# A change to a kernel

A Trainium2 kernel in raw Bass. Each change is traced through the code before it is run; then its result is given, and at the end why.

## The inputs

From the reference program:

~~~python
kernel_name = 'mk_gnn_resnorm_d2_gnn_r64_40e1db'
~~~

The reference program's inputs, by name, type and shape:

~~~text
x: float32 [100000, 32]
src: int32 [25000]
dst: int32 [25000]
edge_attr_3: float32 [25000, 3]
edge_weight: float32 [25000]
edge_weight1: float32 [25000, 1]
L0_gnn_W1: float32 [96, 32]
L0_gnn_b1: float32 [32]
L0_gnn_W2: float32 [32, 32]
L0_gnn_b2: float32 [32]
L0_gnn_W3: float32 [32, 32]
L0_gnn_b3: float32 [32]
L0_gnn_W4: float32 [32, 32]
L0_gnn_b4: float32 [32]
L1_gnn_w1: float32 [1, 64]
L1_gnn_b1: float32 [64]
L1_gnn_w2: float32 [64, 384]
L1_gnn_b2: float32 [384]
~~~

## The kernel

This version passes the check below. Parts that the changes do not touch are left out, as marked.

~~~python
from contextlib import ExitStack
from math import sqrt
import concourse.bass as bass
from concourse import mybir
F32 = mybir.dt.float32
BF16 = mybir.dt.bfloat16
I32 = mybir.dt.int32
ALU = mybir.AluOpType
ACT = mybir.ActivationFunctionType
AX_X = mybir.AxisListType.X
P = 128
N, E, D = 100000, 25000, 32
J = 4
WIN = P * J
NW = -(-N // WIN)
NPAD = NW * WIN
NT = -(-E // P)
HT = NT // 2
QT = NT // 4
LO = 64
G = 4
NG = NT // G
NB = NW // G
BC = G * P
BURST, LINED = 8, 7
U = 7
NU = NT // U
UP = (U + 1) // 2
ROW = P + 8
PAD_NODE = N + P
OTHER = 1 << 17
FAR = float(1 << 40)
EPS = 1e-5
HID, RC = 64, 384
IN_RANGE = "a prefix sum of counts that add up to the number of rows"
assert NT == NW and NG * G == NT and NB == NG and 2 * HT == NT and NG % 7 == 0
assert PAD_NODE + NT * P - E <= NPAD <= OTHER and NPAD * P < 1 << 24
C_00 = 0.25
C_10 = sqrt(3.0 / 32.0)
C_11_0 = sqrt(1.0 / 32.0)
C_11_1 = sqrt(3.0 / 64.0)
C_11_2 = 0.375
def wait(eng, sem, value):
    if value > 0:
        eng.wait_ge(sem, value)
def act_copy(act, out, in_):
    return act.activation(out, in_, ACT.Copy)
class Count:
    def __init__(self, sem):
        self.sem, self.n = sem, 0
    def up(self, instruction):
        instruction.then_inc(self.sem, 1)
        self.n += 1
def staged(stages, n):
    for s in range(n + len(stages) - 1):
        for k in reversed(range(len(stages))):
            if stages[k] and 0 <= s - k < n:
                stages[k](s - k)
def gnn_kernel(nc, x, x_t, dst, src, ea, ew, ew1, w0, b0, rwc, rwb, out):
    def dram(name, shape):
        return nc.dram_tensor(name, shape, F32, kind="Internal").ap()
    def windows(a):
        return a.rearrange("(w p j) f -> p w (j f)", p=P, j=J)
    out_w = windows(out)
    x1_d = dram("x1_d", (NPAD, D))
    x1_w = windows(x1_d)
    ew_d = dram("ew_d", (NT, P))
    placed = [dram(f"placed{c}", (NT + 1, P, ROW)) for c in range(2)]
    with ExitStack() as ctx:
        def sb(name, shape, dt=F32):
            return ctx.enter_context(nc.sbuf_tensor(name, shape, dt))
        def scope():
            stack = ExitStack()
            return stack, lambda name, shape, dt=F32: stack.enter_context(nc.sbuf_tensor(name, shape, dt))
        def sem(name):
            return ctx.enter_context(nc.semaphore(name))
        def ring(make, name, n, *a):
            return [make(f"{name}{h}", *a) for h in range(n)]
        early, sb_e = scope()
        oh = sb_e("oh", [P, NT, NW], BF16)
        cnt_sb = sb_e("cnt_sb", [QT, 4, NW], BF16)
        cum = sb_e("cum", [LO + QT, 2, 2 * NW], BF16)
        pick = sb_e("pick", [LO + QT, QT], BF16)
        under = sb_e("under", [QT, LO + QT], BF16)
        upto = sb_e("upto", [QT, LO + QT], BF16)
        esel = sb_e("esel", [P, 2 * QT - 1], BF16)
        tot_sb = sb_e("tot_sb", [HT, 2, P])
        ubig = sb_e("ubig", [HT, 2, NW])
        lower = sb_e("lower", [P, P], BF16)
        every = sb_e("every", [P, P], BF16)
        ones = sb_e("ones", [HT, P])
        cmp_sb = sb_e("cmp_sb", [HT, 2, NT])
        startc = sb_e("startc", [HT, 2])
        start_ci = sb_e("start_ci", [HT, 2], I32)
        junk = ring(sb_e, "junk", 4, [P, NW])
        start_f = sb_e("start_f", [1, NW])
        start_i = sb_e("start_i", [1, NW], I32)
        vectors, sb_v = scope()
        relsq = sb_v("relsq", [P, NT, 3])
        rsum = sb_v("rsum", [P, NT])
        rnorm = sb_v("rnorm", [P, NT])
        rinv = sb_v("rinv", [P, NT])
        iota_i = sb_v("iota_i", [P, NW], I32)
        vectors.close()
        rw_raw = sb_e("rw_raw", [P, RC])
        rw_t = sb_e("rw_t", [P, 8, 8])
        rb_raw = sb_e("rb_raw", [P, RC])
        rb = sb_e("rb", [P, 16, 24])
        rb_h = sb_e("rb_h", [P, 16, 24], BF16)
        half = sb_e("half", [P, 1])
        piece = sb_e("piece", [P, 3])
        early.close()
        res = sb("res", [P, NW, P])
        rec = sb("rec", [P, NT, 8])
        src_i = sb("src_i", [P, NT], I32)
        jm = sb("jm", [P, NT, J])
        iota = sb("iota", [P, NW])
        w128 = sb("w128", [P, NW])
        wxb = sb("wxb", [P, 2, NT])
        wx_i = sb("wx_i", [1, 2, NT], I32)
        t0_i = sb("t0_i", [1, 2, NW], I32)
# ... lines 122 to 143 left out
        ordered, sb_o = scope()
        lined = ring(sb_o, "lined", LINED, [P, G, D])
        other_i = sb_o("other_i", [P, NT], I32)
        size = sb_o("size", [P, NT])
        near = sb_o("near", [P, NT])
        whole_i = sb_o("whole_i", [P, NT], I32)
        row_i = sb_o("row_i", [P, NT], I32)
        part_f = sb_o("part_f", [P, 2, NT])
        bit = sb_o("bit", [P, 2, NT])
        kqs = sb_o("kqs", [P, NT])
        wjs = sb_o("wjs", [P, NT, J])
        ordered.close()
        walks, sb_w = scope()
        pw = ring(sb_w, "pw", 6, [P, G, ROW])
        woh = ring(sb_w, "woh", 4, [P, G, P])
        xin = ring(sb_w, "xin", 4, [P, BC])
        scatters, sb1 = scope()
        key_i = sb1("key_i", [P, 2, NT], I32)
        pos_i = sb1("pos_i", [P, 2, NT], I32)
        wj = sb1("wj", [P, NT, J])
        p_i = sb1("p_i", [P, NT], I32)
        bit_i = sb1("bit_i", [P, 2, NT], I32)
        bit_f = sb1("bit_f", [P, 2, NT])
        other_f = sb1("other_f", [P, NT])
        pcol_i = sb1("pcol_i", [P, 1], I32)
        pcol = sb1("pcol", [P, 1])
        gat = sb1("gat", [P, NT, D])
        pay = ring(sb1, "pay", 4, [P, G, ROW])
        xt = ring(sb1, "xt", 2, [P, P])
        w_f = sb1("w_f", [P, 2, NT])
        kq_f = sb1("kq_f", [P, NT])
        j_f = sb1("j_f", [P, 2, NT])
        key_t = sb1("key_t", [P, 2, NT], I32)
        ew_c = sb1("ew_c", [P, NT])
        ew1_c = sb1("ew1_c", [P, NT])
        rel = sb1("rel", [P, NT, 3])
        pos_f = sb1("pos_f", [P, 2, NT])
        src_j = sb1("src_j", [P, NT], I32)
        zrow = sb1("zrow", [P, ROW])
        scatters.close()
        mlp, sb2 = scope()
        ewt = sb2("ewt", [HT, 2, P])
        src_n = sb2("src_n", [P, NT], I32)
        j_i = sb2("j_i", [P, NT], I32)
        j_n = sb2("j_n", [P, NT])
        hid = [ring(sb2, f"hid{n}_", 2, [P, BC]) for n in range(4)]
        hx = ring(sb2, "hx", 2, [P, BC])
        both = ring(sb2, "both", 2, [P, BC])
        ysq = ring(sb2, "ysq", 2, [P, BC])
        ssq = ring(sb2, "ssq", 2, [P, 2 * G * J])
        vps = sb2("vps", [P, 2 * G * J])
        newt = sb2("newt", [P, 2 * G * J])
        root = ring(sb2, "root", 2, [P, 2 * G * J])
        mlp.close()
        walks.close()
        layer_1, sb3 = scope()
        gat1 = ring(sb3, "gat1", 3, [P, U, D])
        arow = ring(sb3, "arow", 2, [P, UP * P])
        ht = ring(sb3, "ht", 2, [P, UP * P])
        rsb = sb3("rsb", [P, U, 16, 24])
        feat5 = ring(sb3, "feat5", 2, [P, U, 8, 5])
        fd = ring(sb3, "fd", 2, [P, U, 2, 8])
        fk = ring(sb3, "fk", 2, [P, U, 3, 2, 8])
        dprod = sb3("dprod", [P, U, 8, 3])
        kp = sb3("kp", [P, 2, U, 8, 3])
        prod = ring(sb3, "prod", 2, [P, U, 16, 40])
        rq = sb3("rq", [P, U, 8, 3])
        msg = sb3("msg", [P, U, D])
        rest = sb3("rest", [P, U, D])
        mean = sb3("mean", [P, U])
        msgc = sb3("msgc", [P, U, D])
        pay1 = ring(sb3, "pay1", 2, [P, U, P])
        oh1 = ring(sb3, "oh1", 2, [P, U, P])
        layer_1.close()
        pw4 = ring(sb, "pw4", 6, [P, G, ROW])
        kr4 = ring(sb, "kr4", 3, [P, G])
        away4 = ring(sb, "away4", 2, [P, G, P])
        oh4 = ring(sb, "oh4", 3, [P, G, P])
        sq4 = ring(sb, "sq4", 3, [P, BC])
        out4 = ring(sb, "out4", 3, [P, BC])
        ssq4 = ring(sb, "ssq4", 2, [P, 4 * G * J])
        root4 = ring(sb, "root4", 2, [P, 4 * G * J])
        vps4 = sb("vps4", [P, 4 * G * J])
        newt4 = sb("newt4", [P, 4 * G * J])
        psum = [ctx.enter_context(nc.psum_tensor(f"bank{n}", [P, 512], F32)) for n in range(8)]
        s_key, s_eld, s_wld, s_dummy = sem("s_key"), sem("s_eld"), sem("s_wld"), sem("s_dummy")
        s_iota, s_zero, s_fill, s_const = sem("s_iota"), sem("s_zero"), sem("s_fill"), sem("s_const")
        s_rsum, s_norm, s_rec, s_wj = sem("s_rsum"), sem("s_norm"), sem("s_rec"), sem("s_wj")
        s_dve = sem("s_dve")
        s_oh, s_cnt, s_cnt_sb, s_tot, s_tot_sb = sem("s_oh"), sem("s_cnt"), sem("s_cnt_sb"), sem("s_tot"), sem("s_tot_sb")
        s_start, s_low, s_base, s_base_sb, s_cmp, s_wx, s_step = sem("s_start"), sem("s_low"), sem("s_base"), sem("s_base_sb"), sem("s_cmp"), sem("s_wx"), sem("s_step")
        s_rank, s_pos, s_pos_i = sem("s_rank"), sem("s_pos"), sem("s_pos_i")
        s_split, s_rt, s_sel, s_dist, s_tile, s_perm = sem("s_split"), sem("s_rt"), sem("s_sel"), sem("s_dist"), sem("s_tile"), sem("s_perm")
        s_begin, s_past, s_size = sem("s_begin"), sem("s_past"), sem("s_size")
        s_other, s_order = sem("s_other"), sem("s_order")
        s_lined, s_gat = ring(sem, "s_lined", LINED + 1), sem("s_gat")
        s_turned, s_xt, s_proj, s_pay, s_meta = sem("s_turned"), sem("s_xt"), sem("s_proj"), sem("s_pay"), sem("s_meta")
        s_store, s_place = ring(sem, "s_store", 4), ring(sem, "s_place", 4)
        s_pw, s_xin, s_woh, s_wmm, s_add = ring(sem, "s_pw", 6), ring(sem, "s_xin", 4), sem("s_woh"), sem("s_wmm"), sem("s_add")
        s_res, s_back, s_kr = sem("s_res"), sem("s_back"), sem("s_kr")
        s_apart, s_away, s_hot = sem("s_apart"), sem("s_away"), sem("s_hot")
        s_ewt, s_ewt_sb, s_ewd = sem("s_ewt"), sem("s_ewt_sb"), sem("s_ewd")
        m_mm = ring(sem, "m_mm", 5)
        m_act = ring(sem, "m_act", 4)
        m_sum, m_hx, m_sq, m_ssq, m_root, m_x1 = sem("m_sum"), sem("m_hx"), sem("m_sq"), sem("m_ssq"), sem("m_root"), sem("m_x1")
        m_st, s_rw, s_rwld, s_spare = sem("m_st"), sem("s_rw"), sem("s_rwld"), sem("s_spare")
        c_gat, c_arow, c_pst, c_away, c_oh = ring(sem, "c_gat", 3), ring(sem, "c_arow", 2), ring(sem, "c_pst", 2), sem("c_away"), sem("c_oh")
        c_feat, c_kp, c_fk, c_ht, c_r, c_rsb = sem("c_feat"), sem("c_kp"), sem("c_fk"), sem("c_ht"), sem("c_r"), sem("c_rsb")
        c_prod, c_sum, c_scal, c_pay, c_mm, c_msg = sem("c_prod"), sem("c_sum"), sem("c_scal"), sem("c_pay"), sem("c_mm"), sem("c_msg")
        z_pw, z_kr, z_away, z_oh, z_mm = ring(sem, "z_pw", 6), sem("z_kr"), sem("z_away"), sem("z_oh"), sem("z_mm")
        z_y, z_sq, z_ssq, z_root, z_out = sem("z_y"), sem("z_sq"), sem("z_ssq"), sem("z_root"), sem("z_out")
        z_st = ring(sem, "z_st", 3)
        S_FIRST, S_EXTRA, D_EXTRA, D_FIRST = (NG * n for n in range(4))
        def pw_landed(i):
            return sum(16 * G if m // NG in (0, 3) else 16 for m in range(i % 6, i + 1, 6))
        def freed(eng, n):
            if n <= D_FIRST:
                wait(eng, s_wmm, n)
            else:
                wait(eng, m_mm[0], n - D_FIRST)
        LATE = 2
        ORDER = [(0, q) for q in range(NG - LATE)] + [(1, q) for q in range(LATE)]
        ORDER += [(0, q) for q in range(NG - LATE, NG)] + [(1, q) for q in range(LATE, NG)]
        BOTH = NG + LATE
        def at(c, q):
            return ORDER.index((c, q))
        def groups_of(c, h, i=2 * NG):
            return len([m for m in range(h, i, 4) if ORDER[m][0] == c])
        def slot_free(eng, i):
            if i >= 4:
                c = ORDER[i - 4][0]
                eng.wait_ge((s_store, s_place)[c][i % 4], (16, 16 * G)[c] * groups_of(c, i % 4, i))
        def all_stored(eng):
            for h in range(4):
                eng.wait_ge(s_store[h], 16 * groups_of(0, h))
        def all_placed(eng):
            for h in range(4):
                eng.wait_ge(s_place[h], 16 * G * groups_of(1, h))
        def added(i):
            return G * min(max(i - S_EXTRA, 0), 2 * NG)
        ADDED = added(D_FIRST)
        def batch(b):
            return res[:, G * b:G * b + G, :]
        def flat(b):
            return batch(b).rearrange("p w c -> p (w c)")
        def nodes(a):
            return a.rearrange("p (n f) -> p n f", f=D)
        def rows(b):
            return batch(b).rearrange("p w (j f) -> p (w j) f", f=D)
        def wins(a):
            return a.rearrange("p (w c) -> p w c", w=G)
        def quarter(bank, k):
            return psum[bank][:, P * k:P * k + P]
        def pair_of(n):
            return psum[n // 2 % 4][:, 0:2 * NW]
        def column(n):
            return pair_of(n)[:, NW * (n % 2):NW * (n % 2) + NW]
        def start_of(m):
            return psum[m // 2][0:LO + QT, NW * (m % 2):NW * (m % 2) + NW]
        def first_rows(sp, to, c, b, landed):
            _, tiles = nc.values_load_multi_w_load_instructions(
                t0_i[0:1, c, G * b:G * b + G], engines=[mybir.EngineType.SP], min_val=0, max_val=NT,
                skip_runtime_bounds_check_because=IN_RANGE)
            for k in range(G):
                sp.dma_start(to[:, k, :], placed[c][bass.ds(tiles[k], 1)].rearrange("t p r -> p (t r)")).then_inc(landed, 16)
        AHEAD, COUNTS, RANKS = 5, 3, 2
        HEAD = -(-(NU - AHEAD) // COUNTS)
        RANKED = HEAD + 1 + -(-NG // RANKS)
        FIRSTS, FIRST_FROM, EXTRAS = 2, 2, 2
        EXTRA_FROM = FIRST_FROM + -(-NG // FIRSTS)
        WALKED = EXTRA_FROM + -(-NG // EXTRAS) + 2
        def count_steps(q):
            return range(min(AHEAD + COUNTS * q, NU), min(AHEAD + COUNTS * (q + 1), NU))
        def rank_groups(q):
            return [NG + g for g in range(max(RANKS * (q - HEAD - 1), 0), min(max(RANKS * (q - HEAD), 0), NG))]
        def first_steps(q):
            return range(min(FIRSTS * max(q - FIRST_FROM, 0), NG), min(FIRSTS * max(q + 1 - FIRST_FROM, 0), NG))
        def extra_steps(q):
            return range(min(EXTRAS * max(q - EXTRA_FROM, 0), NG), min(EXTRAS * max(q + 1 - EXTRA_FROM, 0), NG))
        assert RANKED < NG and first_steps(EXTRA_FROM - 1).stop == NG and extra_steps(WALKED - 1).stop == NG
        WALK = (4, 5, 0, 1, 2, 3)
        BANK = [(0, 1), (2, 2), (3, 3), (4, 4)]
        HELD = [-1, 0, 0, 0]
        BACK = (5, 6, 7)
        RADIAL = (0, 1, 2, 7)
        block = ctx.enter_context(nc.Block())
        @block.sync
        def _(sp):
            sp.dma_start(key_i[:, 0, :], src).then_inc(s_key, 16)
            sp.dma_start(key_i[:, 1, :], dst).then_inc(s_key, 16)
            sp.dma_start(ew1_c[:, :], ew1).then_inc(s_eld, 16)
            sp.dma_start(ew_c[:, :], ew).then_inc(s_eld, 16)
            sp.dma_start(rel[:, :, :], ea).then_inc(s_eld, 16)
            sp.dma_start(wsl[:, :, :], w0).then_inc(s_wld, 16)
            sp.dma_start(bias[:, :], b0).then_inc(s_wld, 16)
            for h in range(2):
                sp.dma_start(rwc_sb[HID * h:HID * h + HID, :], rwc).then_inc(s_wld, 16)
            sp.wait_ge(s_zero, 1)
            for c in range(2):
                sp.dma_start(placed[c][NT], zrow[:, :]).then_inc(s_dummy, 16)
            def load_x(n):
                b = n % NB
                sp.dma_start(wins(xin[n % 4][:, :]), x_t[G * b:G * b + G].rearrange("w p q -> p w q")).then_inc(s_xin[n % 4], 16)
            sp.wait_ge(s_rec, 1)
            for h in range(2):
                sp.dma_start(rw_raw[HID * h:HID * h + HID, :], rwb[0:HID, :]).then_inc(s_rwld, 16)
                sp.dma_start(rb_raw[HID * h:HID * h + HID, :], rwb[HID:HID + 1, :].partition_broadcast(HID)).then_inc(s_rwld, 16)
            for q in range(NG):
                i = at(0, q)
                sp.wait_ge(s_pay, i + 1)
                sp.wait_ge(s_meta, i + 1)
                sp.dma_start(placed[0][G * q:G * q + G].rearrange("t p r -> p t r"), pay[i % 4][:, :, :]).then_inc(s_store[i % 4], 16)
            all_stored(sp)
            sp.wait_ge(s_step, 1)
            sp.wait_ge(s_dummy, 32)
            for b in range(NB):
                if b < 4:
                    load_x(b)
                freed(sp, b - 5)
                first_rows(sp, pw[b % 6], 0, b, s_pw[b % 6])
            def load_extra(i, c):
                g = i % NG
                freed(sp, i - 5)
                wait(sp, s_back, i - 5 - D_EXTRA)
                sp.dma_start(pw[i % 6][:, :, :], placed[c][G * g:G * g + G].rearrange("t p r -> p t r")).then_inc(s_pw[i % 6], 16)
            for i in range(S_EXTRA, S_EXTRA + NG):
                load_extra(i, 0)
            all_placed(sp)
            for i in range(D_EXTRA, D_EXTRA + NG):
                load_extra(i, 1)
            for b in range(NB):
                i = D_FIRST + b
                freed(sp, i - 5)
                wait(sp, s_back, min(i - 5 - D_EXTRA, NG))
                first_rows(sp, pw[i % 6], 1, b, s_pw[i % 6])
                if b >= 5:
                    wait(sp, m_hx, b - 8)
                    load_x(NB + b - 5)
            for b in range(NB - 5, NB):
                wait(sp, m_hx, b - 3)
                load_x(NB + b)
            sp.wait_ge(s_ewt_sb, 1)
            sp.dma_start(ew_d.rearrange("(h r) q -> r h q", h=2), ewt[:, :, :]).then_inc(s_ewd, 16)
            sp.wait_ge(m_x1, NB)
            sp.wait_ge(s_ewd, 16)
            def load_weights(g):
                h = g % 2
                wait(sp, c_ht, g - 1)
                for o in range(2):
                    n = (U + 1 - o) // 2
                    sp.dma_start(arow[h][HID * o:HID * o + HID, 0:P * n].rearrange("p (t q) -> p t q", t=n),
                                 ew_d[U * g + o:U * g + U:2, :].partition_broadcast(HID)).then_inc(c_arow[h], 16)
            def store_3(g):
                h = g % 2
                sp.wait_ge(c_pay, g + 1)
                sp.dma_start(placed[1][U * g:U * g + U, :, 0:P].rearrange("t p r -> p t r"), pay1[h][:, :, :]).then_inc(c_pst[h], 16)
            load_weights(0)
            for g in range(NU + 2):
                if g + 1 < NU:
                    load_weights(g + 1)
                if g >= 2:
                    store_3(g - 2)
            for h in range(2):
                sp.wait_ge(c_pst[h], 16 * len(range(h, NU, 2)))
            sp.wait_ge(c_mm, NU)
            for b in range(NB):
                wait(sp, z_mm, b - 5)
                first_rows(sp, pw4[b % 6], 1, b, z_pw[b % 6])
            for h in range(3):
                sp.wait_ge(z_st[h], 16 * len(range(h, NB, 3)))
        @block.gpsimd
        def _(pool):
            pool.iota(iota_i[:, :], [[1, NW]], base=0, channel_multiplier=0).then_inc(s_iota, 1)
            pool.iota(pcol_i[:, :], [[0, 1]], base=0, channel_multiplier=1).then_inc(s_iota, 1)
            pool.wait_ge(s_key, 32)
            def gather(t):
                pool.indirect_dma_start(gat[:, t, :], None, x,
                                        bass.IndirectOffsetOnAxis(ap=key_i[:, 0, t:t + 1], axis=0)).then_inc(s_gat, 16)
            def gather_lined(i):
                wait(pool, s_turned, at(0, i - LINED) + 1 if i >= LINED else 0)
                for k in range(G):
                    t = G * i + k
                    pool.indirect_dma_start(lined[i % LINED][:, k, :], None, x,
                                            bass.IndirectOffsetOnAxis(ap=other_i[:, t:t + 1], axis=0)).then_inc(s_lined[i % (LINED + 1)], 16)
            def place(q):
                i = at(1, q)
                pool.wait_ge(s_pos_i, NG + q + 1)
                pool.wait_ge(s_pay, i + 1)
                pool.wait_ge(s_meta, i + 1)
                for k in range(G):
                    t = G * q + k
                    pool.indirect_dma_start(placed[1].rearrange("t p r -> (t p) r"),
                                            bass.IndirectOffsetOnAxis(ap=pos_i[:, 1, t:t + 1], axis=0),
                                            pay[i % 4][:, k, :], None).then_inc(s_place[i % 4], 16)
            for t in range(NT):
                if 0 <= t - BURST < NU:
                    pool.wait_ge(s_oh, t - BURST + 1)
                gather(t)
            pool.wait_ge(s_other, 1)
            for i in range(NG):
                gather_lined(i)
            for q in range(NG):
                place(q)
            for g in range(NG):
                i = D_EXTRA + g
                pool.wait_ge(s_pw[i % 6], pw_landed(i))
                pool.tensor_tensor(kr[:, G * g:G * g + G], wxb[:, 1, G * g:G * g + G], pw[i % 6][:, :, P], ALU.subtract).then_inc(s_kr, 1)
                pool.tensor_copy(rec[:, G * g:G * g + G, :], pw[i % 6][:, :, P:ROW]).then_inc(s_back, 1)
            def residual_2(b):
                h = b % 2
                pool.wait_ge(m_act[3], b + 1)
                pool.wait_ge(s_xin[(NB + b) % 4], 16 * ((NB + b) // 4 + 1))
                wait(pool, m_mm[4], b - 1)
                pool.tensor_tensor(hx[h][:, :], hid[3][h][:, :], xin[(NB + b) % 4][:, :], ALU.add).then_inc(m_hx, 1)
            def store_2(b):
                pool.wait_ge(m_x1, b + 1)
                pool.dma_start(x1_w[:, G * b:G * b + G, :], batch(b)).then_inc(m_st, 16)
            staged([residual_2, None, None, None, None, store_2], NB)
            pool.wait_ge(m_st, 16 * NB)
            def gather_3(g):
                wait(pool, c_feat, g - 2)
                for k in range(U):
                    t = U * g + k
                    pool.indirect_dma_start(gat1[g % 3][:, k, :], None, x1_d,
                                            bass.IndirectOffsetOnAxis(ap=src_i[:, t:t + 1], axis=0)).then_inc(c_gat[g % 3], 16)
            for g in range(NU):
                gather_3(g)
            def scale_4(b):
                pool.wait_ge(z_root, b // 4 + 1)
                wait(pool, z_st[b % 3], 16 * (b // 3))
                r = root4[(b // 4) % 2][:, G * J * (b % 4):G * J * (b % 4) + G * J]
                pool.tensor_tensor(nodes(out4[b % 3][:, :]), rows(b), r.unsqueeze(2).broadcast_to([P, G * J, D]), ALU.mult).then_inc(z_out, 1)
            def apart_4(b):
                pool.wait_ge(z_pw[b % 6], 16 * G * (b // 6 + 1))
                wait(pool, z_away, b - 2)
                pool.tensor_tensor(kr4[b % 3][:, :], w128[:, G * b:G * b + G], pw4[b % 6][:, :, P], ALU.subtract).then_inc(z_kr, 1)
            staged([apart_4] + [None] * 9 + [scale_4], NB)
        @block.scalar
        def _(act):
            act.wait_ge(s_rsum, 1)
            act.activation(rnorm[:, :], rsum[:, :], ACT.Sqrt).then_inc(s_norm, 1)
            def sort_head(c):
                act.wait_ge(s_cnt, c + 1)
                for h in range(2):
                    ins = act_copy(act, cnt_sb[:, 2 * h:2 * h + 2, :], psum[h][0:QT, 0:2 * NW].rearrange("p (s w) -> p s w", s=2))
                ins.then_inc(s_cnt_sb, 1)
                act.wait_ge(s_tot, c + 1)
                act_copy(act, tot_sb[:, :, :], psum[4][0:HT, 0:2 * P].rearrange("p (m t) -> p m t", m=2)).then_inc(s_tot_sb, 1)
            def sort_steps(c):
                act.wait_ge(s_base, c + 1)
                act_copy(act, startc[:, :], psum[5][0:HT, 256:260].rearrange("p (c t) -> p c t", c=2)[:, :, 0])
                act_copy(act, start_f[:, :], psum[5][0:1, 0:NW]).then_inc(s_base_sb, 1)
            def whole(g):
                c, q = g // NG, g % NG
                act.wait_ge(s_pos, G * g + G)
                act_copy(act, pos_i[:, c, G * q:G * q + G], pos_f[:, c, G * q:G * q + G]).then_inc(s_pos_i, 1)
            def turned(i):
                act.wait_ge(s_turned, i + 1)
                wait(act, s_proj, i - 1)
                act_copy(act, xt[i % 2][:, :], psum[6][:, 0:P]).then_inc(s_xt, 1)
            def meta(i):
                c, q = ORDER[i]
                slot_free(act, i)
                if c == 0:
                    act_copy(act, pay[i % 4][:, :, P], kqs[:, G * q:G * q + G]).then_inc(s_meta, 1)
                else:
                    act_copy(act, pay[i % 4][:, :, P:ROW], rec[:, G * q:G * q + G, :]).then_inc(s_meta, 1)
            def columns_of(g):
                act.wait_ge(s_split, g + 1)
                wait(act, s_sel, g - 2)
                act_copy(act, rt_f[g % 3][:, :, :], rt_i[g % 2][:, :, :]).then_inc(s_rt, 1)
            def distance(g):
                act.wait_ge(s_rt, g + 1)
                wait(act, s_tile, g - 1)
                for k in range(G):
                    ins = act.activation(tile_d[g % 2][:, k, :], iota[:, :], ACT.Abs, bias=rt_f[g % 3][:, 1, k:k + 1], scale=-1.0)
                ins.then_inc(s_dist, 1)
            def tile_ones(g):
                act.wait_ge(s_dist, g + 1)
                wait(act, s_perm, G * (g - 1))
                act.activation(tile_oh[g % 2][:, :, :], tile_d[g % 2][:, :, :], ACT.Relu, bias=1.0, scale=-1.0).then_inc(s_tile, 1)
            sort_head(0)
            for s in range(NG + 3):
                if s < NG:
                    whole(s)
                if s == 0:
                    sort_steps(0)
# ... lines 531 to 552 left out
            def away_from(i):
                g = i % NG
                act.wait_ge(s_apart if i < D_EXTRA else s_kr, g + 1)
                freed(act, i - 3)
                for k in range(1, G):
                    t = G * g + k
                    ins = act.activation(woh[i % 4][:, k, :], iota[:, 0:P], ACT.Abs, bias=kr[:, t:t + 1])
                ins.then_inc(s_away, 1)
            def hot_from(i):
                act.wait_ge(s_away, i - S_EXTRA + 1)
                act.activation(woh[i % 4][:, 1:G, :], woh[i % 4][:, 1:G, :], ACT.Relu, bias=1.0, scale=-1.0).then_inc(s_hot, 1)
# ... lines 564 to 582 left out
            def tanh(n, b):
                h = b % 2
                act.wait_ge(m_mm[n] if n else m_sum, b + 1)
                if n < 3:
                    wait(act, m_mm[n + 1], b - 1)
                else:
                    wait(act, m_hx, b - 1)
                act.activation(hid[n][h][:, :], psum[BANK[n][h]][:, :] if n else both[h][:, :], ACT.Tanh, bias=bias[:, n:n + 1]).then_inc(m_act[n], 1)
            def square_2(b):
                act.wait_ge(m_mm[4], b + 1)
                wait(act, m_ssq, b - 1)
                act.activation(ysq[b % 2][:, :], psum[BACK[b % 3]][:, :], ACT.Square, scale=D ** -0.5).then_inc(m_sq, 1)
            act.wait_ge(s_add, ADDED)
            staged([None, None] + [lambda b, n=n: tanh(n, b) for n in range(4)] + [None, square_2], NB)
            def hidden_3(g):
                h = g % 2
                act.wait_ge(c_arow[h], 32 * (g // 2 + 1))
                wait(act, c_r, U * (g - 1))
                act.activation(ht[h][:, :], arow[h][:, :], ACT.Relu, bias=rwc_sb[:, 1:2], scale=rwc_sb[:, 0:1]).then_inc(c_ht, 1)
# ... lines 602 to 614 left out
            def radial_3(g):
                wait(act, c_prod, g)
                for k in range(U):
                    act.wait_ge(c_r, U * g + k + 1)
                    act_copy(act, rsb[:, k, :, :], psum[RADIAL[(U * g + k) % 4]][:, 0:RC].rearrange("p (v u) -> p v u", v=16)).then_inc(c_rsb, 1)
            def away_from_3(g):
                wait(act, c_mm, g - 1)
                for k in range(U):
                    t = U * g + k
                    ins = act.activation(oh1[g % 2][:, k, :], iota[:, 0:P], ACT.Abs, bias=kr[:, t:t + 1])
                ins.then_inc(c_away, 1)
            def hot_3(g):
                act.wait_ge(c_away, g + 1)
                act.activation(oh1[g % 2][:, :, :], oh1[g % 2][:, :, :], ACT.Relu, bias=1.0, scale=-1.0).then_inc(c_oh, 1)
            def sums_3(g):
                act.wait_ge(c_sum, g + 1)
                wait(act, c_msg, g)
                ps = psum[3 + g % 2][:, 0:40 * U].rearrange("p (t u) -> p t u", t=U)
                act_copy(act, msg[:, :, 0:8], ps[:, :, 0:8])
                act_copy(act, rest[:, :, :], ps[:, :, 8:40]).then_inc(c_scal, 1)
# ... lines 635 to 649 left out
            def square_4(b):
                act.wait_ge(z_y, b + 1)
                wait(act, z_ssq, b - 2)
                act.activation(wins(sq4[b % 3][:, :]), batch(b), ACT.Square, scale=D ** -0.5).then_inc(z_sq, 1)
            def store_4(b):
                act.wait_ge(z_out, b + 1)
                act.dma_start(out_w[:, G * b:G * b + G, :], wins(out4[b % 3][:, :])).then_inc(z_st[b % 3], 16)
            act.wait_ge(c_mm, NU)
            def away_from_4(b):
                act.wait_ge(z_kr, b + 1)
                wait(act, z_oh, b - 1)
                for k in range(G):
                    ins = act.activation(away4[b % 2][:, k, :], iota[:, 0:P], ACT.Abs, bias=kr4[b % 3][:, k:k + 1])
                ins.then_inc(z_away, 1)
            def hot_4(b):
                act.wait_ge(z_away, b + 1)
                wait(act, z_mm, b - 2)
                act.activation(oh4[b % 3][:, :, :], away4[b % 2][:, :, :], ACT.Relu, bias=1.0, scale=-1.0).then_inc(z_oh, 1)
            staged([away_from_4, hot_4, None, None, None, square_4] + [None] * 5 + [store_4], NB)
        @block.tensor
        def _(pe):
            pe.wait_ge(s_const, 1)
            def count(c, n):
                pe.wait_ge(s_oh, NU * c + n + 1)
                for pair in range(U * n // 2, U * (n + 1) // 2):
                    h, r = pair // QT, pair % QT
                    ins = pe.matmul(psum[h][0:QT, 0:2 * NW], esel[:, QT - 1 - r:2 * QT - 1 - r],
                                    oh[:, 2 * pair:2 * pair + 2, :].rearrange("p t w -> p (t w)"), start=r == 0, stop=r == QT - 1)
                if n == NU - 1:
                    ins.then_inc(s_cnt, 1)
            def sort_head(c):
                pe.wait_ge(s_cnt_sb, c + 1)
                for m in range(2):
                    for h in range(4):
                        ins = pe.matmul(psum[4][0:HT, P * m:P * m + P], cnt_sb[0:QT, h, HT * m:HT * m + HT], every[0:QT, :],
                                        start=h == 0, stop=h == 3)
                ins.then_inc(s_tot, 1)
                pe.wait_ge(s_tot_sb, c + 1)
                for n in range(4):
                    for m in range(2):
                        pe.matmul(start_of(n), tot_sb[:, m, 0:LO + QT], ubig[:, m, :], start=m == 0, stop=False)
                    for a in range(n - n % 2):
                        pe.matmul(start_of(n), every[0:QT, 0:LO + QT], cnt_sb[:, a, :], start=False, stop=False)
                    a = n - n % 2
                    pe.matmul(start_of(n), (upto if n % 2 else under)[:, :], cnt_sb[:, a, :], start=False, stop=False)
                    ins = pe.matmul(start_of(n), under[:, :], cnt_sb[:, a + 1, :], start=False, stop=True)
                ins.then_inc(s_start, 1)
            def sort_steps(c):
                for m in range(2):
                    pe.matmul(psum[5][0:1, 0:NW], tot_sb[:, m, 0:1], ubig[:, m, :], start=m == 0, stop=m == 1)
                for n in range(2):
                    for m in range(2):
                        ins = pe.matmul(psum[5][0:HT, 256 + 2 * n:258 + 2 * n], ubig[:, m, HT * n:HT * n + HT], tot_sb[:, m, 0:2],
                                        start=m == 0, stop=m == 1)
                ins.then_inc(s_base, 1)
                pe.wait_ge(s_cmp, c + 1)
                for m in range(2):
                    ins = pe.matmul(psum[4][:, 0:NT], ones[:, :], cmp_sb[:, m, :], start=m == 0, stop=m == 1)
                ins.then_inc(s_wx, 1)
            def rank(g):
                pe.wait_ge(s_low, g // NG + 1)
                for k in range(0, G, 2):
                    n, t = G * g + k, G * (g % NG) + k
                    h, r = t // 2 // QT, t // 2 % QT
                    wait(pe, s_pos, n - 6)
                    pe.matmul(pair_of(n), lower[:, :], oh[:, t:t + 2, :].rearrange("p t w -> p (t w)"), start=True, stop=False)
                    pe.matmul(pair_of(n), pick[:, r:r + 1].broadcast_to([LO + QT, P]), cum[:, h, :],
                              start=False, stop=True).then_inc(s_rank, 1)
            def permute_tiles(g):
                pe.wait_ge(s_sel, g + 1)
                pe.wait_ge(s_tile, g + 1)
                for k in range(G):
                    t = G * g + k
                    for v in range(2):
                        ins = pe.matmul(psum[4 + 2 * v][:, 0:NT], sel[g % 2][:, k, v, :], tile_oh[g % 2][:, k, :], start=t == 0, stop=t == NT - 1)
                    ins.then_inc(s_perm, 1)
            def windows_of():
                pe.wait_ge(s_past, 1)
                for m in range(2):
                    pe.matmul(psum[5][:, 0:NT], every[0:HT, :], tile_past[:, m, :], start=m == 0, stop=False)
                for m in range(2):
                    pe.matmul(psum[5][:, 0:NT], row_from[:, m, :], tile_is[:, m, :], start=False, stop=m == 1)
            def turn_rows(i):
                c, q = ORDER[i]
                if c == 0:
                    pe.wait_ge(s_lined[q % (LINED + 1)], 16 * G * (q // (LINED + 1) + 1))
                    rows_0 = lined[q % LINED][:, :, :]
                else:
                    rows_0 = gat[:, G * q:G * q + G, :]
                wait(pe, s_xt, i)
                pe.transpose(psum[6][:, 0:P], rows_0.rearrange("p t f -> p (t f)"), ident[:, :]).then_inc(s_turned, 1)
            def project(i):
                pe.wait_ge(s_xt, i + 1)
                wait(pe, s_pay, i)
                pe.matmul(psum[7][:, 0:P], xt[i % 2][:, :], wsl[:, 1 - ORDER[i][0], :], start=True, stop=True).then_inc(s_proj, 1)
            for n in range(NU):
                count(0, n)
            sort_head(0)
            rank(0)
            for s in range(NG + 4):
                if s + 1 < NG:
                    rank(s + 1)
                if s == 0:
                    sort_steps(0)
                if s == 4:
                    pe.wait_ge(s_step, 1)
                    windows_of()
                if s >= 4:
                    permute_tiles(s - 4)
            pe.wait_ge(s_wld, 64)
            pe.wait_ge(s_pos, NT)
            for n in range(AHEAD):
                count(1, n)
            pe.wait_ge(s_order, 1)
            for i in range(BOTH):
                if ORDER[i] == (1, 0):
                    pe.wait_ge(s_gat, 16 * NT)
                turn_rows(i)
                if i:
                    project(i - 1)
                for n in count_steps(i):
                    count(1, n)
                if i == HEAD:
                    sort_head(1)
                    sort_steps(1)
                for g in rank_groups(i):
                    rank(g)
            project(BOTH - 1)
            turn_rows(BOTH)
            def walk_first(b):
                pe.wait_ge(s_xin[b % 4], 16 * (b // 4 + 1))
                pe.wait_ge(s_woh, b + 1)
                wait(pe, s_res, b - 5)
                bank = WALK[b % 6]
                pe.matmul(psum[bank][:, :], wsl[:, 2, :], xin[b % 4][:, :], start=True, stop=False)
                for k in range(G):
                    ins = pe.matmul(quarter(bank, k), pw[b % 6][:, k, 0:P], woh[b % 4][:, k, :], start=False, stop=k == G - 1)
                ins.then_inc(s_wmm, 1)
            def walk_extra(i):
                bank = WALK[i % 6]
                pe.wait_ge(s_woh, i + 1)
                pe.wait_ge(s_hot, i - S_EXTRA + 1)
                wait(pe, s_add, added(i - 5))
                for k in range(G):
                    ins = pe.matmul(quarter(bank, k), pw[i % 6][:, k, 0:P], woh[i % 4][:, k, :], start=True, stop=True)
                ins.then_inc(s_wmm, 1)
            pe.wait_ge(s_step, 2)
            pe.wait_ge(s_pos, 2 * NT)
            for q in range(WALKED):
                i = BOTH + q
                if i < 2 * NG:
                    project(i)
                if i + 1 < 2 * NG:
                    turn_rows(i + 1)
                for b in first_steps(q):
                    walk_first(b)
                for g in extra_steps(q - 1):
                    if g == 0:
                        pe.wait_ge(s_res, NB)
                    walk_extra(S_EXTRA + g)
            for i in range(D_EXTRA, D_EXTRA + NG):
                walk_extra(i)
            pe.wait_ge(s_back, NG)
            pe.wait_ge(s_xt, 2 * NG)
            for h in range(2):
                ins = pe.transpose(psum[6][0:HT, P * h:P * h + P], rec[:, HT * h:HT * h + HT, 2], ident[:, :])
            ins.then_inc(s_ewt, 1)
            def turn(b):
                h = b % 2
                i = D_FIRST + b
                pe.wait_ge(s_woh, i + 1)
                wait(pe, m_sum, b - 1)
                for k in range(G):
                    ins = pe.matmul(quarter(BANK[0][h], k), pw[i % 6][:, k, 0:P], woh[i % 4][:, k, :], start=True, stop=True)
                ins.then_inc(m_mm[0], 1)
            def layer(n, b):
                h = b % 2
                pe.wait_ge(m_act[n - 1], b + 1)
                wait(pe, m_act[n], b + HELD[n])
                pe.matmul(psum[BANK[n][h]][:, :], wsl[:, 2 + n, :], hid[n - 1][h][:, :], start=True, stop=True).then_inc(m_mm[n], 1)
            def back(b):
                h = b % 2
                pe.wait_ge(m_hx, b + 1)
                if b == 1:
                    pe.wait_ge(s_ewt_sb, 1)
                wait(pe, m_x1, b - 2)
                for k in range(G):
                    ins = pe.matmul(quarter(BACK[b % 3], k), hx[h][:, P * k:P * k + P], centre[:, :], start=True, stop=True)
                ins.then_inc(m_mm[4], 1)
            pe.wait_ge(s_add, ADDED)
            staged([turn, None, None] + [lambda b, n=n: layer(n, b) for n in range(1, 4)] + [None, back], NB)
            pe.wait_ge(s_rw, 1)
            pe.wait_ge(m_x1, NB)
            def radial(g):
                pe.wait_ge(c_ht, g + 1)
                for k in range(0, U, 2):
                    pair = [(U * g + k + o, HID * o) for o in range(min(2, U - k))]
                    for n, r in pair:
                        wait(pe, c_rsb, n - 3)
                        pe.matmul(psum[RADIAL[n % 4]][:, 0:RC], unit[r:r + HID, :], rb3[r:r + HID, :, :].rearrange("p a b -> p (a b)"),
                                  start=True, stop=False)
                    for n, r in pair:
                        pe.matmul(psum[RADIAL[n % 4]][:, 0:RC], ht[g % 2][r:r + HID, P * (k // 2):P * (k // 2) + P],
                                  rw[r:r + HID, :, :].rearrange("p a b -> p (a b)"), start=False, stop=True).then_inc(c_r, 1)
            def sums(g):
                pe.wait_ge(c_prod, g + 1)
                wait(pe, c_scal, g - 1)
                for v in range(16):
                    ins = pe.matmul(psum[3 + g % 2][:, 0:40 * U].rearrange("p (t u) -> p t u", t=U), ident[:, :], prod[g % 2][:, :, v, :],
                                    start=v == 0, stop=v == 15)
                ins.then_inc(c_sum, 1)
            def extras(g):
                pe.wait_ge(c_oh, g + 1)
                pe.wait_ge(c_pay, g + 1)
                wait(pe, s_add, ADDED + U * g)
                for k in range(U):
                    ins = pe.matmul(quarter(5 + k // G, k % G), oh1[g % 2][:, k, :], pay1[g % 2][:, k, :], start=True, stop=True)
                ins.then_inc(c_mm, 1)
# ... lines 868 to 884 left out
        def _(dve):
            fill = Count(s_fill)
            chain = Count(s_dve)
            def done(ch):
                dve.wait_ge(ch.sem, ch.n)
# ... lines 890 to 917 left out
            dve.wait_ge(s_key, 32)
            chain.up(dve.tensor_scalar(key_t[:, :, :], key_i[:, :, :], 9, None, ALU.logical_shift_right))
            done(chain)
            chain.up(dve.tensor_copy(w_f[:, :, :], key_t[:, :, :]))
            done(chain)
            def ones_of(c, n):
                ts = slice(U * n, U * n + U)
                dve.tensor_tensor(oh[:, ts, :], iota[:, :].unsqueeze(1).broadcast_to([P, U, NW]),
                                  w_f[:, c, ts].unsqueeze(2).broadcast_to([P, U, NW]), ALU.is_equal).then_inc(s_oh, 1)
            def sort_starts(c):
                dve.wait_ge(s_start, c + 1)
                for h in range(2):
                    chain.up(dve.tensor_copy(cum[:, h, :], psum[h][0:LO + QT, 0:2 * NW]))
                done(chain)
                for h in range(2):
                    ins = dve.tensor_tensor(cum[LO:LO + QT, h, :], psum[h][LO:LO + QT, 0:2 * NW], cum[LO:LO + QT, h, :], ALU.subtract)
                ins.then_inc(s_low, 1)
# ... lines 935 to 946 left out
            def place(g):
                for k in range(G):
                    c, t, n = g // NG, G * (g % NG) + k, G * g + k
                    dve.wait_ge(s_rank, n // 2 + 1)
                    wait(dve, s_pos, n - 3)
                    dve.scalar_tensor_tensor(out=junk[n % 4][:, :], in0=iota[:, :], scalar=w_f[:, c, t:t + 1], in1=column(n),
                                             op0=ALU.is_equal, op1=ALU.mult, accum_out=pos_f[:, c, t:t + 1]).then_inc(s_pos, 1)
            def payload(i):
                c, q = ORDER[i]
                dve.wait_ge(s_proj, i + 1)
                slot_free(dve, i)
                ps = psum[7][:, 0:P].rearrange("p (t f) -> p t f", t=G)
                dve.tensor_tensor(pay[i % 4][:, :, 0:P].rearrange("p t (j f) -> p t j f", j=J),
                                  ps.unsqueeze(2).broadcast_to([P, G, J, D]),
                                  (wj if c else wjs)[:, G * q:G * q + G, :].unsqueeze(3).broadcast_to([P, G, J, D]), ALU.mult).then_inc(s_pay, 1)
            for n in range(NU):
                ones_of(0, n)
            chain.up(dve.tensor_scalar(key_t[:, :, :], key_i[:, :, :], 2, None, ALU.logical_shift_right))
            done(chain)
            chain.up(dve.tensor_copy(kq_f[:, :], key_t[:, 1, :]))
            chain.up(dve.tensor_scalar(p_i[:, :], key_t[:, 0, :], P - 1, None, ALU.bitwise_and))
            chain.up(dve.tensor_copy(other_f[:, :], key_i[:, 1, :]))
            done(chain)
            chain.up(dve.tensor_scalar(key_t[:, :, :], key_i[:, :, :], 3, None, ALU.bitwise_and))
            for n in range(2):
                chain.up(dve.tensor_scalar(bit_i[:, n, :], key_i[:, 0, :], 1 << n, None, ALU.bitwise_and))
            chain.up(dve.scalar_tensor_tensor(out=val[:, :], in0=p_i[:, :], scalar=float(OTHER), in1=other_f[:, :], op0=ALU.mult, op1=ALU.add))
            done(chain)
# ... lines 975 to 998 left out
            dve.tensor_copy(rec[:, :, 2], ew_c[:, :])
            chain.up(dve.tensor_copy(src_j[:, :], key_i[:, 0, :]))
            done(chain)
            dve.scalar_tensor_tensor(out=rec[:, :, 1], in0=src_j[:, :], scalar=float(J), in1=j_f[:, 1, :],
# ... lines 1003 to 1005 left out
            def split(g):
                dve.wait_ge(s_pos_i, g + 1)
                wait(dve, s_rt, g - 1)
                dve.tensor_scalar(rt_i[g % 2][:, 0, :], pos_i[:, 0, G * g:G * g + G], P - 1, None, ALU.bitwise_and)
                dve.tensor_scalar(rt_i[g % 2][:, 1, :], pos_i[:, 0, G * g:G * g + G], 7, None, ALU.logical_shift_right).then_inc(s_split, 1)
            def select(g):
                dve.wait_ge(s_rt, g + 1)
                for k in range(G):
                    t = G * g + k
                    wait(dve, s_perm, t - 2 * G + 1)
                    for v, values in enumerate((val, ew1_c)):
                        ins = dve.tensor_scalar(sel[g % 2][:, k, v, :], iota[:, 0:P], rt_f[g % 3][:, 0, k:k + 1], values[:, t:t + 1], ALU.is_equal, ALU.mult)
                ins.then_inc(s_sel, 1)
# ... lines 1019 to 1112 left out
            def hot_extra(i, c):
                g = i % NG
                ts = slice(G * g + 1, G * g + G)
                dve.wait_ge(s_pw[i % 6], pw_landed(i))
                if c == 0:
                    dve.tensor_tensor(kr[:, ts], wxb[:, c, ts], pw[i % 6][:, 1:G, P], ALU.subtract).then_inc(s_apart, 1)
                freed(dve, i - 3)
                dve.tensor_scalar(woh[i % 4][:, 0, :], iota[:, 0:P], wxb[:, c, G * g:G * g + 1], pw[i % 6][:, 0, P:P + 1],
                                  ALU.add, ALU.is_equal).then_inc(s_woh, 1)
            def hot_first(i):
                dve.wait_ge(s_pw[i % 6], pw_landed(i))
                freed(dve, i - 3)
                for k in range(G):
                    ins = dve.tensor_scalar(woh[i % 4][:, k, :], iota[:, 0:P], float(P * (G * (i % NG) + k)), pw[i % 6][:, k, P:P + 1],
                                            ALU.add, ALU.is_equal)
                ins.then_inc(s_woh, 1)
            add = Count(s_add)
            def add_tiles(bank, t0, n, c):
                _, to = nc.values_load_multi_w_load_instructions(
                    wx_i[0:1, c, t0:t0 + n], engines=[mybir.EngineType.DVE], min_val=0, max_val=NW - 1,
                    skip_runtime_bounds_check_because=IN_RANGE)
                for k in range(n):
                    into = res[:, bass.ds(to[k], 1), :].rearrange("p o c -> p (o c)")
                    wait(dve, add.sem, add.n)
                    add.up(dve.tensor_tensor(into, into, quarter(bank + k // G, k % G), ALU.add))
            def add_extra(i, c):
                dve.wait_ge(s_wmm, i + 1)
                add_tiles(WALK[i % 6], G * (i % NG), G, c)
# ... lines 1141 to 1177 left out
            def scale_2(b):
                r = root[(b // 2) % 2][:, G * J * (b % 2):G * J * (b % 2) + G * J]
                dve.tensor_tensor(rows(b), nodes(psum[BACK[b % 3]][:, :]), r.unsqueeze(2).broadcast_to([P, G * J, D]), ALU.mult).then_inc(m_x1, 1)
            def norm_2(b):
                pair, o = b // 2, G * J * (b % 2)
                dve.wait_ge(m_sq, b + 1)
                dve.tensor_reduce(ssq[pair % 2][:, o:o + G * J], nodes(ysq[b % 2][:, :]), AX_X, ALU.add).then_inc(m_ssq, 1)
                if b % 2 or b == NB - 1:
                    n = o + G * J
                    dve.wait_ge(m_ssq, b + 1)
                    newton(vps[:, 0:n], root[pair % 2][:, 0:n], newt[:, 0:n], ssq[pair % 2][:, 0:n], m_root)
                    dve.wait_ge(m_root, pair + 1)
                    for a in range(2 * pair, b + 1):
                        scale_2(a)
            def sum_2(b):
                h = b % 2
                dve.wait_ge(m_mm[0], b + 1)
                wait(dve, m_act[0], b - 1)
                dve.tensor_tensor(both[h][:, :], psum[BANK[0][h]][:, :], flat(b), ALU.add).then_inc(m_sum, 1)
# ... lines 1197 to 1207 left out
                def along(a):
                    return rec[:, U * g:U * g + U, 3 + a:6 + a].unsqueeze(2).broadcast_to([P, U, 8, 3])
# ... lines 1210 to 1217 left out
            def products_3(g):
                h = g % 2
                dve.wait_ge(c_fk, g + 1)
                dve.wait_ge(c_rsb, U * (g + 1))
                wait(dve, c_sum, g - 1)
                dve.tensor_tensor(prod[h][:, :, :, 0:16], rsb[:, :, :, 0:16],
                                  fd[h][:, :, :, :].rearrange("p t a v -> p t (a v)").unsqueeze(3).broadcast_to([P, U, 16, 16]), ALU.mult)
                for i in range(3):
                    ins = dve.tensor_tensor(prod[h][:, :, :, 16 + 8 * i:24 + 8 * i], rsb[:, :, :, 16:24],
                                            fk[h][:, :, i, :, :].rearrange("p t a v -> p t (a v)").unsqueeze(3).broadcast_to([P, U, 16, 8]), ALU.mult)
                ins.then_inc(c_prod, 1)
# ... lines 1229 to 1247 left out
            def extras_3(g):
                dve.wait_ge(c_mm, g + 1)
                add_tiles(5, U * g, U, 1)
# ... lines 1251 to 1261 left out
            def add_4(b):
                dve.wait_ge(z_mm, b + 1)
                done(add)
                dve.tensor_tensor(batch(b), batch(b), wins(psum[b % 4][:, :]), ALU.add).then_inc(z_y, 1)
            def norm_4(b):
                four, o = b // 4, G * J * (b % 4)
                dve.wait_ge(z_sq, b + 1)
                dve.tensor_reduce(ssq4[four % 2][:, o:o + G * J], nodes(sq4[b % 3][:, :]), AX_X, ALU.add).then_inc(z_ssq, 1)
                if b % 4 == 3 or b == NB - 1:
                    n = o + G * J
                    dve.wait_ge(z_ssq, b + 1)
                    wait(dve, z_out, 4 * (four - 1))
                    newton(vps4[:, 0:n], root4[four % 2][:, 0:n], newt4[:, 0:n], ssq4[four % 2][:, 0:n], z_root)
            staged([add_4, None, None, norm_4], NB)
_INS = ["x", "src", "dst", "edge_attr_3", "edge_weight", "edge_weight1",
        "L0_gnn_W1", "L0_gnn_b1", "L0_gnn_W2", "L0_gnn_b2", "L0_gnn_W3", "L0_gnn_b3", "L0_gnn_W4", "L0_gnn_b4",
        "L1_gnn_w1", "L1_gnn_b1", "L1_gnn_w2", "L1_gnn_b2"]
def kernel(**inputs):
# ... lines 1280 to 1284 left out
    def columns(v, fill):
        v = np.concatenate([v, fill.astype(v.dtype)])
        return v.reshape((NT, P) + v.shape[1:]).swapaxes(0, 1)
    def diagonal(w):
        out = np.zeros((P, P), w.dtype)
        for j in range(J):
            out[D * j:D * j + D, D * j:D * j + D] = w
        return out
# ... lines 1293 to 1295 left out
    arrays = {
# ... lines 1297 to 1302 left out
        "ew1": columns(a["edge_weight1"].reshape(-1), np.zeros(more)),
        "w0": np.stack([diagonal(w) for w in (w1[0:D], w1[D:2 * D], w1[2 * D:3 * D], a["L0_gnn_W2"], a["L0_gnn_W3"], a["L0_gnn_W4"])], axis=1),
        "b0": np.stack([np.tile(a[f"L0_gnn_b{n}"].reshape(-1), J) for n in range(1, 5)], axis=1),
        "rwc": np.stack([a["L1_gnn_w1"].reshape(-1), a["L1_gnn_b1"].reshape(-1)], axis=1),
        "rwb": np.concatenate([a["L1_gnn_w2"], a["L1_gnn_b2"].reshape(1, -1)]),
    }
    nc = bacc.Bacc("TRN2", target_bir_lowering=False, num_devices=1)
    arrays = {f"in_{n}": np.ascontiguousarray(v) for n, v in arrays.items()}
    args = [nc.dram_tensor(n, v.shape, mybir.dt.from_np(v.dtype), kind="ExternalInput").ap() for n, v in arrays.items()]
    out = nc.dram_tensor("out", (NPAD, D), F32, kind="ExternalOutput").ap()
# ... lines 1313 to 1316 left out
~~~

## The check

Each version is built for the chip and then run in the instruction-level simulator with its race detector on. The run must end, and the outputs must be finite and agree with the reference within bounds. A version can fail by a data race, a semaphore race, a deadlock, NaN or inf, wrong values, a read of memory that it has not written, or a refusal by the build. The simulator fills memory that was never written with NaN and refuses most reads of bytes that still belong to an earlier tile.

## Change 1, to the kernel above

~~~diff
--- before.py
+++ after.py
@@ -236,7 +236,7 @@
         s_split, s_rt, s_sel, s_dist, s_tile, s_perm = sem("s_split"), sem("s_rt"), sem("s_sel"), sem("s_dist"), sem("s_tile"), sem("s_perm")
         s_begin, s_past, s_size = sem("s_begin"), sem("s_past"), sem("s_size")
         s_other, s_order = sem("s_other"), sem("s_order")
-        s_lined, s_gat = ring(sem, "s_lined", LINED + 1), sem("s_gat")
+        s_lined, s_gat = ring(sem, "s_lined", LINED + 1), ring(sem, "s_gat", G)
         s_turned, s_xt, s_proj, s_pay, s_meta = sem("s_turned"), sem("s_xt"), sem("s_proj"), sem("s_pay"), sem("s_meta")
         s_store, s_place = ring(sem, "s_store", 4), ring(sem, "s_place", 4)
         s_pw, s_xin, s_woh, s_wmm, s_add = ring(sem, "s_pw", 6), ring(sem, "s_xin", 4), sem("s_woh"), sem("s_wmm"), sem("s_add")
@@ -417,8 +417,9 @@
             pool.iota(pcol_i[:, :], [[0, 1]], base=0, channel_multiplier=1).then_inc(s_iota, 1)
             pool.wait_ge(s_key, 32)
             def gather(t):
+                wait(pool, s_gat[t % G], 16 * (t // G))
                 pool.indirect_dma_start(gat[:, t, :], None, x,
-                                        bass.IndirectOffsetOnAxis(ap=key_i[:, 0, t:t + 1], axis=0)).then_inc(s_gat, 16)
+                                        bass.IndirectOffsetOnAxis(ap=key_i[:, 0, t:t + 1], axis=0)).then_inc(s_gat[t % G], 16)
             def gather_lined(i):
                 wait(pool, s_turned, at(0, i - LINED) + 1 if i >= LINED else 0)
                 for k in range(G):
@@ -763,7 +764,8 @@
             pe.wait_ge(s_order, 1)
             for i in range(BOTH):
                 if ORDER[i] == (1, 0):
-                    pe.wait_ge(s_gat, 16 * NT)
+                    for k in range(G):
+                        pe.wait_ge(s_gat[k], 16 * NG)
                 turn_rows(i)
                 if i:
                     project(i - 1)
~~~

### Trace

1. The hunks in order.
- Semaphore table: `s_gat` turns from one semaphore into `ring(sem, "s_gat", G)`, four semaphores `s_gat0` to `s_gat3`.
- Pool, `gather(t)`: a wait on `s_gat[t % G]` for `16 * (t // G)` is added, and the DMA's increment moves to `s_gat[t % G]`. The buffers are `gat`, `key_i` and `x`, with unchanged indices.
- PE: the single wait `16 * NT` before `ORDER[i] == (1, 0)` becomes four waits for `16 * NG`.

2. Constants: NT = ceil(25000/128) = 196, NW = ceil(100000/512) = 196, G = 4, NG = 49, NU = 196/7 = 28. The assert `NG * G == NT` holds, so each residue of t modulo 4 has exactly 49 gathers.

3. Does the table still fit? Adding up the printed `sem(...)` and `ring(sem, ...)` calls gives 39 through `s_order`, 8 for `s_lined`, 1 for the old `s_gat`, 5 for the turned/pay line (53), 8 for store and place (61), 13 for the walk line (74), 9 through `s_ewt` and its pair (83), 19 through `s_spare` (102), 21 for the c names (123) and 18 for the z names (141). The new count is 144. The Trainium skill's overview gives 256 per core, of which some are reserved; the change adds only three to the 141 before, so the table likely still fits. The generated names `s_gat0..3` match no other printed name; `c_gat` is separate.

4. Does any printed line still use `s_gat` as a bare semaphore? The printed uses are the table, `gather` and the PE wait, and all three were changed. Some scalar and vector lines are left out, and nothing printed points to a use of `s_gat` there.

5. First trips of `gather`. For t = 0..3, `t // G` is 0 and `wait` skips because `value > 0` is false; each DMA adds 16 to its own semaphore. t = 4 waits `s_gat0 >= 16`, which only gather 0 can meet, then issues the second DMA on `s_gat0`. t = 8 first waits `s_oh >= 1`, then `s_gat0 >= 32`.
Middle trip, t = 98: residue 2, wait `s_gat2 >= 384`; gathers 2, 6, ..., 94 are 24 DMAs, 384 exactly.
Last trip, t = 195: residue 3, wait `s_gat3 >= 768`; 48 earlier DMAs, 768. Final value 49 * 16 = 784 on every member.

6. Can a partial increment of a later DMA help meet an earlier wait? The DMA page warns that two DMAs in flight on one semaphore can do that. Here gather t is issued only after its wait has seen gather t-4 complete, so when a threshold 16m is waited for, exactly m DMAs have been issued on that semaphore. The value cannot reach 16m without all of them, and nothing clears it. This closes by `wait(pool, s_gat[t % G], 16 * (t // G))` standing before the DMA.

7. Could the new wait block Pool for ever? The awaited DMAs are already issued, they read `key_i` loaded under `s_key >= 32`, and completion needs nothing further from Pool's program. Interleaved waits on `s_oh` reach 28 at t = 35; `ones_of(0, n)` on the vector engine depends on `key_i`, `iota` and `w_f`. The iotas Pool supplies come before the gathers. The later `s_other` wait stands after all the gathers, as before. Pool is only slowed, and no printed predecessor of the gathers waits for a gather to finish. No cycle arises.

8. PE side. `ORDER` puts 47 entries of pass 0 first, so (1, 0) is at i = 47, below BOTH = 51. There PE waits `s_gat[0..3] >= 784`. The four waits together need all 196 gathers, the same set as 3136 on one semaphore. Is any read of `gat` earlier? `turn_rows` for c = 0 reads `lined`; c = 1 reads `gat[:, G*q:G*q+G, :]` only from i = 47 onward, after the waits, including those of the later walk loop. The loop name `k` clobbers nothing: `count`, `rank` and `project` bind their own locals.

9. Memory reuse: `gat` lies in `scatters`, later overlaid by `mlp` and `layer_1` buffers. Those users were ordered after the transposes and, through PE's wait, after every gather; that chain carries the same completions now. Destinations `gat[:, t, :]` are disjoint per t, so concurrent gathers do not collide. No allocation grows.

10. Operand legality: `wait_ge` on Pool and PE is a sequencer wait, and the increment stays 16 per DMA as the skill demands. No data value changes.

11. Weighing: no fault was found. The riskiest access is PE's transpose of `gat` at i = 47, closed by `pe.wait_ge(s_gat[k], 16 * NG)` over all four members. The forecast is that the run ends with the same values and a clean race report.

Verdict before the run: it passes the check (chance of passing: 96 in 100).

### Result

The version passed the check. It also gave the right result on a Trainium2 chip.

## Why change 1 passed

A near version failed with a semaphore race:

~~~text
SemaphoreRace: Pool (I-5174) waits for semaphore $147 s_gat >= 16, which can be met by Pool (I-5165) (incremented it to 16) and also by Pool (I-5171) (incremented it to 48): on hardware the wait may pass after either.
~~~

From that version to this one:

~~~diff
--- before.py
+++ after.py
@@ -24,5 +24,4 @@
 BC = G * P
 BURST, LINED = 8, 7
-IN_FLIGHT = 3
 U = 7
 NU = NT // U
@@ -238,5 +237,5 @@
         s_begin, s_past, s_size = sem("s_begin"), sem("s_past"), sem("s_size")
         s_other, s_order = sem("s_other"), sem("s_order")
-        s_lined, s_gat = ring(sem, "s_lined", LINED + 1), sem("s_gat")
+        s_lined, s_gat = ring(sem, "s_lined", LINED + 1), ring(sem, "s_gat", G)
         s_turned, s_xt, s_proj, s_pay, s_meta = sem("s_turned"), sem("s_xt"), sem("s_proj"), sem("s_pay"), sem("s_meta")
         s_store, s_place = ring(sem, "s_store", 4), ring(sem, "s_place", 4)
@@ -419,14 +418,11 @@
             pool.wait_ge(s_key, 32)
             def gather(t):
-                wait(pool, s_gat, 16 * (t - IN_FLIGHT + 1))
+                wait(pool, s_gat[t % G], 16 * (t // G))
                 pool.indirect_dma_start(gat[:, t, :], None, x,
-                                        bass.IndirectOffsetOnAxis(ap=key_i[:, 0, t:t + 1], axis=0)).then_inc(s_gat, 16)
+                                        bass.IndirectOffsetOnAxis(ap=key_i[:, 0, t:t + 1], axis=0)).then_inc(s_gat[t % G], 16)
             def gather_lined(i):
                 wait(pool, s_turned, at(0, i - LINED) + 1 if i >= LINED else 0)
                 for k in range(G):
                     t = G * i + k
-                    if t >= IN_FLIGHT:
-                        m, r = (t - IN_FLIGHT) // G, (t - IN_FLIGHT) % G
-                        pool.wait_ge(s_lined[m % (LINED + 1)], 16 * (G * (m // (LINED + 1)) + r + 1))
                     pool.indirect_dma_start(lined[i % LINED][:, k, :], None, x,
                                             bass.IndirectOffsetOnAxis(ap=other_i[:, t:t + 1], axis=0)).then_inc(s_lined[i % (LINED + 1)], 16)
@@ -438,8 +434,4 @@
                 for k in range(G):
                     t = G * q + k
-                    if t >= IN_FLIGHT:
-                        m, r = (t - IN_FLIGHT) // G, (t - IN_FLIGHT) % G
-                        h = at(1, m) % 4
-                        pool.wait_ge(s_place[h], 16 * (G * groups_of(1, h, at(1, m)) + r + 1))
                     pool.indirect_dma_start(placed[1].rearrange("t p r -> (t p) r"),
                                             bass.IndirectOffsetOnAxis(ap=pos_i[:, 1, t:t + 1], axis=0),
@@ -773,5 +765,6 @@
             for i in range(BOTH):
                 if ORDER[i] == (1, 0):
-                    pe.wait_ge(s_gat, 16 * NT)
+                    for k in range(G):
+                        pe.wait_ge(s_gat[k], 16 * NG)
                 turn_rows(i)
                 if i:
~~~

The change makes Pool wait partway through a run of gathers, and such a wait is sound only if no later DMA can help fill the count. Before gather t, `wait(pool, s_gat[t % G], 16 * (t // G))` asks for all the increments of exactly the t // G gathers already issued on that semaphore; the next on it comes after the wait. At t = 4 only gather 0 has raised `s_gat[0]`; at t = 195 the 48 earlier ones give 768. PE's four waits for `16 * NG` = 784 are the final totals, so they need all 196 gathers.

The near version kept one `s_gat` and waited `16 * (t - IN_FLIGHT + 1)`. With `IN_FLIGHT = 3` its first real wait, at t = 3, is for 16 while gathers 0, 1 and 2 are in flight. The message fits: I-5165 takes the count to 16 and I-5171 to 48, likely gathers 0 and 2. The rule comes from the message and from the Trainium skill's DMA page: DMAs in flight that share a semaphore can fill a partial threshold before the earlier one has landed. The kernel before the change also shared one semaphore, but there `16 * NT` was the full total, which no subset of gathers meets.

The trace in hindsight. Step 6 decided it: exactly m DMAs are issued on a semaphore when 16m is awaited, which is the very property the near version lacks. Step 8 closes the consumer. Recounted: 141 semaphores before and 144 after, thresholds 384 at t = 98 and 768 at t = 195, total 784, (1, 0) at index 47, BOTH = 51. Step 4 rested partly on left-out lines for other uses of `s_gat`, and step 9 named no line for the order between the transposes and the later buffers; the pass settles both for the simulator, and the chip run gave the right result.

To carry over. When a wait is added that throttles DMAs in flight, count how many DMAs have been issued on the awaited semaphore at that point: the threshold must equal all of their increments, as one semaphore per in-flight slot makes it, or leave out only increments that are ordered after the ones it counts; a partial threshold on a shared semaphore is a race when an increment it leaves out is ordered neither after the wait nor after the increments it counts.
